# A change to a kernel

A Trainium2 kernel in raw Bass. Each change is traced through the code before it is run; then its result is given, and at the end why.

## The inputs

The reference program's inputs, by name, type and shape:

~~~text
x: float32 [6250, 160]
src: int32 [206250]
dst: int32 [206250]
edge_attr_16: float32 [206250, 16]
edge_attr_4: float32 [206250, 4]
edge_attr_64: float32 [206250, 64]
L0_gnn_gamma_s: float32 [64]
L0_gnn_beta_s: float32 [64]
L0_gnn_gamma_v: float32 [32]
L0_gnn_Ws_src: float32 [64, 64]
L0_gnn_Wv_src: float32 [32, 32]
L0_gnn_Ws_dst: float32 [64, 64]
L0_gnn_Wv_dst: float32 [32, 32]
L0_gnn_W_rbf: float32 [16, 224]
L0_gnn_W_alpha: float32 [96, 64]
L0_gnn_alpha_dot: float32 [1, 4, 16]
L0_gnn_Ws_val: float32 [96, 64]
L0_gnn_Wv_val: float32 [128, 32]
L0_gnn_Wg: float32 [64, 32]
L0_gnn_w2_ss: float32 [64]
L0_gnn_w2_sv: float32 [64]
L0_gnn_w2_vs: float32 [32]
L0_gnn_w2_vv0: float32 [32]
L0_gnn_w2_vv1: float32 [32]
L0_gnn_Ws_vlin: float32 [96, 64]
L0_gnn_Wv_vlin: float32 [128, 32]
L0_gnn_Wps: float32 [64, 64]
L0_gnn_Wpv: float32 [32, 32]
L1_gnn_si_w0: float32 [64, 64]
L1_gnn_si_w1: float32 [32, 32]
L1_gnn_lin1_w0: float32 [64, 64]
L1_gnn_lin1_w1: float32 [32, 32]
L1_gnn_tp_weight: float32 [64, 224]
L1_gnn_lin2_w0: float32 [96, 64]
L1_gnn_lin2_w1: float32 [96, 32]
~~~

## The kernel

This version passes the check below. Parts that the changes do not touch are left out, as marked.

~~~python
from contextlib import ExitStack
import concourse.bass as bass
from concourse import mybir
import numpy as np
ALU = mybir.AluOpType
ACT = mybir.ActivationFunctionType
AX = mybir.AxisListType.X
F32 = mybir.dt.float32
I32 = mybir.dt.int32
P = 128
NODES = 6250
EDGES = 206250
CS, CV, H, AS, AV, NB = 64, 32, 4, 16, 8, 16
V3 = 3 * CV
C = CS + V3
BLOCKS = -(-NODES // P)
SUPER = -(-EDGES // 512) + (-(-EDGES // 512)) % 2
STEPS = SUPER + BLOCKS - 1
SCANG = -(-SUPER * 4 // P)
SCANT = SCANG * P
WY = 224
BIG = 1.5e38
FAR = 1 << 20
EPS = 1e-5
STEPS += STEPS % 2
PACK = [
    ("ident", 128, 128), ("ones", 128, 128), ("iota", 128, 128), ("count", 128, STEPS), ("sidx", 128, 4),
    ("ts0", 64, 128), ("tv0", 96, 192), ("gamma_s", 64, 1), ("beta_s", 64, 1), ("gamma_v", 96, 1),
    ("wy", 64, WY), ("m1_0", 128, 200), ("m1_1", 128, 96), ("m1_2", 96, 96), ("val_t", 64, 128),
    ("wg", 64, 32), ("adot", 128, 72), ("m2_0", 128, 96), ("m2_1", 128, 96), ("m2_2", 128, 96),
    ("r2_0", 128, 1), ("r2_1", 128, 1), ("r2_2", 128, 1), ("k1_0", 128, 1), ("k1_1", 128, 1),
    ("k2_0", 128, 1), ("k2_1", 128, 1), ("k2_2", 128, 1), ("wps", 64, 64), ("wpv", 96, 96),
    ("ts1", 64, 128), ("tv1", 96, 192), ("tp", 128, 224),
    ("l2s", 96, 64), ("l2v", 96, 32),
]
PLACE, PACKW = {}, 0
for _name, _rows, _cols in PACK:
    PLACE[_name] = (_rows, PACKW, _cols)
    PACKW += _cols
class At:
    def __init__(self, n, turn, place, size):
        self.n, self.turn, self.place, self.size = n, turn, place, size
        self.quarter, self.slot4 = turn * (size // 4) + place // 4, place % 4
        self.half, self.slot = turn * (size // 2) + place // 2, place % 2
# ... lines 45 to 47 left out
    def inside(self, count):
        return not isinstance(self.n, int) or 0 <= self.n < count
def loop(eng, body, first, last, count, size=8):
    lo = 8
    hi = (count - 8) // size * size
    for m in range(first, lo):
        body(At(m, m // size, m % size, size))
    with eng.Fori(lo // size, hi // size) as i:
        for u in range(size):
            body(At(size * i + u, i, u, size))
    for m in range(hi, last):
        body(At(m, m // size, m % size, size))
def wait(eng, sem, value):
    if not isinstance(value, int) or value > 0:
        eng.wait_ge(sem, value)
def gnn(nc, io):
# ... lines 64 to 67 left out
    with ExitStack() as top:
# ... lines 69 to 74 left out
        psum = top.enter_context(nc.psum_tensor("psum", [P, 8, 512], F32))
# ... lines 76 to 78 left out
        def w(name):
            rows, at, cols = PLACE[name]
            return pack[0:rows, at:at + cols]
# ... lines 82 to 95 left out
def constants(nc, g):
    w, io, pack = g["w"], g["io"], g["pack"]
    scaled = [("m1_0", "k1_0", None), ("m1_1", "k1_1", None), ("m2_0", "k2_0", "r2_0"), ("m2_1", "k2_1", "r2_1"),
# ... lines 99 to 101 left out
    with ExitStack() as ctx:
# ... lines 103 to 113 left out
        loaded = ctx.enter_context(nc.semaphore("const_loaded"))
        chain = ctx.enter_context(nc.semaphore("const_chain"))
        summed = ctx.enter_context(nc.semaphore("const_summed"))
        with nc.Block() as block:
            @block.sync
            def _(sp):
# ... lines 120 to 122 left out
                sp.dma_start(yraw[:, :, :], io["yall"]).then_inc(loaded, 16)
            @block.vector
            def _(dve):
# ... lines 126 to 137 left out
                for name, const, factor in scaled:
                    if factor:
                        ins = dve.tensor_scalar(w(name), w(name), w(const), w(factor), ALU.mult, ALU.mult)
                    else:
                        ins = dve.tensor_scalar(w(name), w(name), w(const), None, ALU.mult)
                for name, const in plain:
                    ins = dve.tensor_scalar(w(name), w(name), const, None, ALU.mult)
                dots_of = w("adot").rearrange("p (h a) -> p h a", a=18)[:, :, 0:AS]
                link(dve.tensor_scalar(dots_of, dots_of, 0.8, None, ALU.mult))
                at = PLACE["tp"][1]
                for a, b, const in ((128, 160, 2 ** -0.5), (160, 192, 0.5), (192, 224, 3 ** -0.5)):
                    ins = dve.tensor_scalar(pack[:, at + a:at + b], pack[:, at + a:at + b], const, None, ALU.mult)
                link(ins)
                dve.wait_ge(summed, 1)
                dve.tensor_scalar(w("m1_0")[:, 136:168], g["banks"][1][:, 0:32], w("k1_0"), None, ALU.mult)
# ... lines 153 to 167 left out
            def _(pe):
# ... lines 169 to 172 left out
                ins.then_inc(summed, 1)
def node_tables(nc, g, tag, values, ts, tv, scales, outputs, base):
    w, banks = g["w"], g["banks"]
    with ExitStack() as ctx:
        def sb(name, shape):
            return ctx.enter_context(nc.sbuf_tensor(f"{tag}_{name}", shape, F32))
        def sem(name):
            return ctx.enter_context(nc.semaphore(f"{tag}_{name}"))
        width = outputs[0].shape[1]
        turn = width - CS
        row = [sb(f"row{u}", [P, C]) for u in range(2)]
        feat = [sb(f"feat{u}", [P, 2, P]) for u in range(2)]
        out = [sb(f"out{u}", [P, 2, width]) for u in range(2)]
        picked, turned, kept, mapped, summed, added = (sem(x) for x in ("picked", "turned", "kept", "mapped", "summed", "added"))
        stored = [sem("stored0"), sem("stored1")]
        b_t, b_s, b_v = banks[0:2], banks[2:4], banks[4:6]
        with nc.Block() as block:
            @block.vector
            def _(dve):
                def body(m):
# ... lines 193 to 200 left out
                    if t.inside(BLOCKS):
# ... lines 202 to 206 left out
                        ins.then_inc(summed, 1)
# ... lines 208 to 212 left out
                loop(dve, body, -1, BLOCKS, BLOCKS)
            @block.tensor
            def _(pe):
                def body(m):
                    t = m + 1
                    if t.inside(BLOCKS):
                        pe.wait_ge(picked, t.n + 1)
                        wait(pe, kept, t.n - 1)
# ... lines 221 to 223 left out
                    if t.inside(BLOCKS):
                        pe.wait_ge(kept, t.n + 1)
                        wait(pe, summed if base is None else added, t.n - 1)
# ... lines 227 to 229 left out
                loop(pe, body, -1, BLOCKS, BLOCKS)
            @block.scalar
            def _(act):
                def body(t):
                    act.wait_ge(turned, t.n + 1)
                    wait(act, mapped, t.n - 1)
                    if scales:
                        act.activation(feat[t.slot][0:CS, 0, :], b_t[t.slot][0:CS, 0:P], ACT.Identity,
                                       bias=w(scales[1]), scale=w(scales[0]))
                        act.activation(feat[t.slot][0:V3, 1, :], b_t[t.slot][0:V3, P:2 * P], ACT.Identity,
                                       scale=w(scales[2])).then_inc(kept, 1)
                    else:
                        act.activation(feat[t.slot][0:CS, 0, :], b_t[t.slot][0:CS, 0:P], ACT.Copy)
                        act.activation(feat[t.slot][0:V3, 1, :], b_t[t.slot][0:V3, P:2 * P], ACT.Copy).then_inc(kept, 1)
                loop(act, body, 0, BLOCKS, BLOCKS)
            @block.sync
            def _(sp):
                def body(t):
                    sp.wait_ge(summed, t.n + 1)
# ... lines 249 to 251 left out
                loop(sp, body, 0, BLOCKS, BLOCKS)
                sp.wait_ge(stored[0], 16 * len(outputs) * ((BLOCKS + 1) // 2))
                sp.wait_ge(stored[1], 16 * len(outputs) * (BLOCKS // 2))
def normalise(nc, g, tag, groups, out):
    with ExitStack() as ctx:
# ... lines 257 to 263 left out
        chain = ctx.enter_context(nc.semaphore(f"{tag}_chain"))
        rooted = ctx.enter_context(nc.semaphore(f"{tag}_rooted"))
        varied = ctx.enter_context(nc.semaphore(f"{tag}_varied"))
        with nc.Block() as block:
            @block.vector
            def _(dve):
# ... lines 270 to 274 left out
                for n, (src, lo, hi, divisor, centre) in enumerate(groups):
                    width = hi - lo
                    spread = [P, BLOCKS, width]
                    if centre:
                        link(dve.tensor_reduce(mean[:, :], src[:, :, lo:hi], AX, ALU.add))
                        link(dve.tensor_scalar(mean1[:, :], mean[:, :], 1.0 / width, None, ALU.mult))
                        link(dve.tensor_tensor(out[:, :, lo:hi], src[:, :, lo:hi],
                                               mean1[:, :].unsqueeze(2).to_broadcast(spread), ALU.subtract))
                        src = out
                    link(dve.tensor_tensor(square[:, :, lo:hi], src[:, :, lo:hi], src[:, :, lo:hi], ALU.mult))
                    link(dve.tensor_reduce(var[:, :], square[:, :, lo:hi], AX, ALU.add))
                    link(dve.tensor_scalar(var1[:, :], var[:, :], 1.0 / divisor, EPS, ALU.mult, ALU.add))
# ... lines 287 to 289 left out
                    link(dve.tensor_tensor(out[:, :, lo:hi], src[:, :, lo:hi],
                                           inv[:, :].unsqueeze(2).to_broadcast(spread), ALU.mult))
# ... lines 292 to 302 left out
def attention_edges(nc, g):
    w, psum, banks, io = g["w"], g["psum"], g["banks"], g["io"]
    with ExitStack() as ctx:
        def sb(name, shape, dt=F32):
            return ctx.enter_context(nc.sbuf_tensor(f"ae_{name}", shape, dt))
        def sem(name):
            return ctx.enter_context(nc.semaphore(f"ae_{name}"))
        idx = [sb(f"idx{u}", [P, 8], I32) for u in range(4)]
        y_early = [sb(f"y_early{u}", [P, 4, 6]) for u in range(4)]
        y_late = [sb(f"y_late{u}", [P, 4, 6]) for u in range(4)]
# ... lines 313 to 320 stand in the diff
        first = [sb(f"first{u}", [P, 4, 352]) for u in range(2)]
        mapped = [sb(f"mapped{u}", [P, 4, 200]) for u in range(2)]
        spare = g["nodes"][:, :, :].rearrange("p b c -> p (b c)")
        gated = [spare[:, 1664 * u:1664 * u + 1664].rearrange("p (k b c) -> p k b c", k=4, c=CV) for u in range(4)]
        second = [sb(f"second{u}", [P, 4, 256]) for u in range(2)]
        scored, bent = sb("scored", [P, 4, 72]), sb("bent", [P, 4, CV])
        logit = [sb(f"logit{u}", [P, 16]) for u in range(2)]
        path2 = sb("path2", [P, 4, V3])
        values = [sb(f"values{u}", [P, 4, P]) for u in range(2)]
        hout = [sb(f"hout{u}", [P, 4, C]) for u in range(4)]
        first_t = [sb(f"first_t{b}", [P, 512]) for b in range(3)]
        second_t = [sb(f"second_t{b}", [P, 512]) for b in range(3)]
        idx_in, early_in, late_in, rin_in, gathered = ([sem(f"{x}{u}") for u in range(4)] for x in (
# ... lines 334 to 347 stand in the diff
        minus = banks[7][:, 0:384].rearrange("p (k x c) -> p k x c", k=4, x=3)
        ya = banks[7][:, 384:404].rearrange("p (k j) -> p k j", k=4)
        yb = banks[7][:, 404:424].rearrange("p (k j) -> p k j", k=4)
        yc = banks[7][:, 424:436].rearrange("p (k j) -> p k j", k=4)
        adot = banks[7][:, 436:508]
        def comps(x):
            return x.rearrange("p k (x c) -> p k x c", c=CV)
        def last(x, count):
            return min(x, count * SUPER) if isinstance(x, int) else x
        with nc.Block() as block:
            @block.sync
            def _(sp):
# ... lines 360 to 366 stand in the diff
                        wait(sp, gathered[t.slot4], 128 * t.quarter)
                        sp.dma_start(idx[t.slot4][:, :], io["eidx"][t.n]).then_inc(idx_in[t.slot4], 16)
                    t = m + 2
                    if t.inside(SUPER):
                        wait(sp, yb_done, t.n - 3)
                        sp.dma_start(y_early[t.slot4][:, :, :].rearrange("p k j -> p (k j)"), io["ey6"][t.n])\
                            .then_inc(early_in[t.slot4], 16)
                    t = m + -1
                    if t.inside(SUPER):
                        wait(sp, yc_done, t.n - 3)
                        wait(sp, scaled, t.n - 3)
                        sp.dma_start(y_late[t.slot4][:, :, :].rearrange("p k j -> p (k j)"), io["ey6"][t.n])\
                            .then_inc(late_in[t.slot4], 16)
# ... lines 380 to 384 left out
                loop(sp, body, -6, SUPER + 5, SUPER, 4)
# ... lines 386 to 388 left out
            def _(pool):
                def body(t):
                    pool.wait_ge(idx_in[t.slot4], 16 * (t.quarter + 1))
                    wait(pool, summed, t.n - 3)
# ... lines 393 to 400 left out
                loop(pool, body, 0, SUPER, SUPER, 4)
            @block.vector
            def _(dve):
# ... lines 404 to 406 left out
                three = [P, 4, 3, CV]
                def cyclic(y5, d):
                    return y5[:, :, d:d + 3].unsqueeze(3).to_broadcast(three)
                def body(m):
                    t = m
                    if t.inside(SUPER):
                        v = comps(msg[:, :, CS:C])
                        dve.wait_ge(summed, t.n + 1)
                        dve.wait_ge(ya_done, t.n + 1)
                        wait(dve, cross_done, t.n)
                        wait(dve, dot_done, t.n)
                        wait(dve, rest_done, t.n - 2)
                        for d, out in enumerate((diag[:, :, :, :], plus[:, :, :, :], minus)):
                            ins = dve.tensor_tensor(out, v, cyclic(ya, d), ALU.mult)
                        ins.then_inc(outer_done, 1)
                    t = m + -2
                    if t.inside(SUPER):
                        dve.wait_ge(mapped_kept, 2 * t.n + 2)
                        wait(dve, scaled, t.n - 3)
                        wait(dve, outer2_done, t.n - 3)
                        dve.tensor_tensor(gated[t.slot4][:, :, 0:8:2, :], comps(mapped[t.slot][:, :, 72:200]),
                                          gated[t.slot4][:, :, 12:13, :].to_broadcast([P, 4, 4, CV]), ALU.mult)\
                            .then_inc(gate_done, 1)
                    t = m
                    if t.inside(SUPER):
                        dve.wait_ge(outer_done, t.n + 1)
                        wait(dve, first_done, t.n)
                        dve.tensor_tensor(cross[:, :, 2::-2, :], plus[:, :, 0:2, :], minus[:, :, 1:3, :], ALU.subtract)
                        dve.tensor_tensor(cross[:, :, 1, :], plus[:, :, 2, :], minus[:, :, 0, :], ALU.subtract).then_inc(cross_done, 1)
                    t = m + 1
                    if t.inside(SUPER):
# ... lines 438 to 465 stand in the diff
                        dve.wait_ge(gate_done, t.n + 1)
                        dve.wait_ge(yb_done, t.n + 1)
                        wait(dve, rest_done, t.n)
                        dve.wait_ge(cross_done, last(t.n + 3, 1))
                        dve.wait_ge(dot_done, last(t.n + 3, 1))
                        for d, out in enumerate((diag[:, :, 0:3, :], plus[:, :, :, :], minus)):
                            dve.tensor_tensor(out, here[:, :, 0:6:2, :], cyclic(yb, d), ALU.mult)
                        dve.wait_ge(yy_kept, t.n + 1)
# ... lines 474 to 489 stand in the diff
                        wait(dve, first_done, t.n)
                        wait(dve, outer_done, t.n)
                        dve.tensor_tensor(msg[:, :, :], gsrc[t.slot4][:, :, :], gdst[t.slot4][:, :, :], ALU.add).then_inc(summed, 1)
                    t = m + -2
                    if t.inside(SUPER):
                        rest = second[t.slot]
                        dve.wait_ge(outer2_done, t.n + 1)
                        wait(dve, pe_turned2, 3 * t.n - 3)
                        dve.wait_ge(first_done, last(t.n + 3, 1))
                        dve.tensor_tensor(gated[t.slot4][:, :, 9:12:2, :], plus[:, :, 0:2, :], minus[:, :, 1:3, :],
# ... lines 500 to 505 stand in the diff
                        dve.wait_ge(yc_done, t.n + 1)
                        wait(dve, values_done, t.n)
                        dve.tensor_tensor(comps(path2[:, :, :]),
                                          values[t.slot][:, :, V3:P].unsqueeze(2).to_broadcast(three),
                                          yc.unsqueeze(3).to_broadcast(three), ALU.mult).then_inc(path2_done, 1)
                    t = m + -2
                    if t.inside(SUPER):
                        wait(dve, logit_done, t.n)
                        dve.tensor_tensor(scored[:, :, :], mapped[t.slot][:, :, 0:72], adot.unsqueeze(1).to_broadcast([P, 4, 72]),
                                          ALU.mult).then_inc(scored_done, 1)
                        dve.wait_ge(rest_done, t.n + 1)
                        dve.tensor_tensor(second[t.slot][:, :, 224:256], dot[:, :, :], bent[:, :, :], ALU.add).then_inc(bent_done, 1)
                    t = m + -4
                    if t.inside(SUPER):
                        dve.wait_ge(path2_done, t.n + 1)
# ... lines 521 to 523 left out
                    if t.inside(SUPER):
                        dve.wait_ge(scored_done, t.n + 1)
                        wait(dve, logit_kept, t.n - 1)
                        dve.tensor_reduce(logit[t.slot][:, :], scored[:, :, :].rearrange("p k (h a) -> p (k h) a", a=18), AX, ALU.add)\
                            .then_inc(logit_done, 1)
                loop(dve, body, -1, SUPER + 4, SUPER, 4)
            @block.tensor
            def _(pe):
                def turn(t, b):
                    lo, rows = P * b, V3 if b == 2 else P
                    for k in range(4):
                        ins = pe.transpose(b_t[b % 2][0:rows, P * k:P * k + P], first[t.slot][:, k, lo:lo + rows], w("ident"))
# ... lines 536 to 544 left out
                def maps(t, half):
                    wait(pe, mapped_kept, 2 * t.n + half)
                    for i in range(2):
                        e = slice(P * (2 * half + i), P * (2 * half + i) + P)
                        pe.matmul(b_m[:, i, 0:200], first_t[0][:, e], w("m1_0"), start=True, stop=False)
                        pe.matmul(b_m[:, i, 200:296], first_t[1][:, e], w("m1_1"), start=False, stop=False)
                        ins = pe.matmul(b_m[:, i, 168:264], first_t[2][0:V3, e], w("m1_2"), start=False, stop=True)
                    ins.then_inc(pe_mapped, 1)
                def values_of(t, half):
                    wait(pe, values_kept, 2 * t.n + half)
# ... lines 555 to 560 left out
                def body(m):
                    t = m + -1
                    if t.inside(SUPER):
                        pe.wait_ge(first_done, t.n + 1)
                        wait(pe, kept2, 3 * t.n - 7)
                        turn(t, 0)
                    t = m + -4
                    if t.inside(SUPER):
                        pe.wait_ge(kept2, 3 * t.n + 3)
                        values_of(t, 0)
                    t = m + -1
                    if t.inside(SUPER):
                        wait(pe, kept2, 3 * t.n - 6)
                        turn(t, 1)
                        pe.wait_ge(kept, 3 * t.n + 1)
# ... lines 576 to 580 left out
                    if t.inside(SUPER):
                        pe.wait_ge(kept, 3 * t.n + 3)
                        maps(t, 0)
                    t = m + -3
                    if t.inside(SUPER):
                        pe.wait_ge(bent_done, t.n + 1)
                        pe.wait_ge(scaled, t.n + 1)
                        pe.wait_ge(kept, last(3 * t.n + 8, 3))
# ... lines 589 to 599 stand in the diff
                        pe.wait_ge(kept, last(3 * t.n + 9, 3))
                        turn2(t, 1)
                    t = m + -1
                    if t.inside(SUPER):
                        maps(t, 1)
                    t = m + -3
                    if t.inside(SUPER):
                        pe.wait_ge(kept2, 3 * t.n + 1)
                        turn2(t, 2)
                loop(pe, body, -1, SUPER + 4, SUPER, 4)
            @block.scalar
            def _(act):
                def keep_maps(t, half):
# ... lines 613 to 615 left out
                    act.activation(gated[t.slot4][:, ks, 8:13:2, :], comps(b_m[:, :, 72:168]), ACT.Sigmoid)
                    act.activation(mapped[t.slot][:, ks, 72:200], b_m[:, :, 168:296], ACT.Copy).then_inc(mapped_kept, 1)
                def keep1(t, b):
                    rows = V3 if b == 2 else P
                    act.wait_ge(pe_turned, 3 * t.n + b + 1)
                    act.activation(first_t[b][0:rows, :], b_t[b % 2][0:rows, :], ACT.Copy).then_inc(kept, 1)
                def keep2(t, b):
                    act.wait_ge(pe_turned2, 3 * t.n + b + 1)
                    act.activation(second_t[b][:, :], b_t[(b + 1) % 2][:, :], ACT.Copy).then_inc(kept2, 1)
                def keep_values(t, half):
# ... lines 626 to 628 left out
                    act.activation(hout[t.slot4][:, ks, 0:CS], b_h[:, :, P:192], ACT.Copy).then_inc(values_kept, 1)
                def body(m):
# ... lines 631 to 635 left out
                    if t.inside(SUPER):
                        wait(act, values_done, t.n - 1)
                        wait(act, stored[t.slot4], 16 * t.quarter)
# ... lines 639 to 653 left out
                    if t.inside(SUPER):
# ... lines 655 to 657 left out
                        act.activation(g["alpha"][:, bass.ds(4 * t.n, 4), :].rearrange("p k h -> p (k h)"), logit[t.slot][:, :], ACT.Copy)\
                            .then_inc(logit_kept, 1)
                    t = m + -1
                    if t.inside(SUPER):
                        wait(act, outer2_done, t.n - 1)
                        act.activation(yy[t.slot][:, :], g["yy"][:, bass.ds(4 * t.n, 4)], ACT.Copy).then_inc(yy_kept, 1)
# ... lines 664 to 669 stand in the diff
                        act.wait_ge(late_in[t.slot4], 16 * (t.quarter + 1))
                        wait(act, pe_turned2, 3 * t.n - 3)
                        for k in range(4):
                            ins = act.activation(second[t.slot][:, k, 32:224].rearrange("p (b c) -> p b c", c=CV), gated[t.slot4][:, k, 0:12:2, :],
                                                 ACT.Identity, scale=y_late[t.slot4][:, k, 0:1])
                        ins.then_inc(scaled, 1)
                    t = m + -3
                    if t.inside(SUPER):
                        keep2(t, 2)
# ... lines 679 to 685 stand in the diff
        def sb(name, shape, dt=F32):
            return ctx.enter_context(nc.sbuf_tensor(f"sm_{name}", shape, dt))
        def sem(name):
            return ctx.enter_context(nc.semaphore(f"sm_{name}"))
        logit = sb("logit", [P, H, SCANT])
        forward = sb("forward", [P, H, SCANT])
# ... lines 692 to 699 left out
        loaded, turned, kept, chain, ended, swapped, carried, returned, shifted, exped, back, back_kept = (
            sem(x) for x in ("loaded", "turned", "kept", "chain", "ended", "swapped", "carried", "returned",
# ... lines 702 to 704 left out
        with nc.Block() as block:
# ... lines 706 to 710 left out
            def _(pe):
                for n, (h, j, cnt) in enumerate(groups):
                    wait(pe, kept, n - 3)
# ... lines 714 to 730 left out
            def _(act):
                for n, (h, j, cnt) in enumerate(groups):
                    act.wait_ge(turned, n + 1)
                    act.activation(logit[:, h, 512 * j:512 * j + P * cnt], banks[n % 4][:, 0:P * cnt], ACT.Copy).then_inc(kept, 1)
# ... lines 735 to 742 left out
            def _(dve):
# ... lines 744 to 753 left out
                link(dve.tensor_scalar(gate[:, :, :], gate[:, :, :], 2 * BIG, -BIG, ALU.mult, ALU.add))
                link(dve.tensor_reduce(whole[:, :], gate[:, :, :], AX, ALU.min))
                link(dve.tensor_copy(whole4[:, :, :], whole[:, :].unsqueeze(2).to_broadcast([P, 2, H])))
                dve.wait_ge(kept, len(groups))
# ... lines 758 to 775 left out
def step_loads(sp, at, table, free, loads):
    s = sp.value_load(table[0:1, bass.ds(at.n, 1)], min_val=0, max_val=SUPER - 1)
    for sem, value in free:
        wait(sp, sem, value)
    for out, src, sem in loads:
        sp.dma_start(out, src[bass.ds(s, 1)].rearrange("a p c -> (a p) c")).then_inc(sem, 16)
def attention_aggregate(nc, g):
    w, banks, io, agg = g["w"], g["banks"], g["io"], g["agg"]
    W = C + H
    with ExitStack() as ctx:
        def sb(name, shape, dt=F32):
            return ctx.enter_context(nc.sbuf_tensor(f"ag_{name}", shape, dt))
        def sem(name):
            return ctx.enter_context(nc.semaphore(f"ag_{name}"))
# ... lines 790 to 794 left out
        loaded = [sem(f"loaded{u}") for u in range(8)]
        nodes_in, zeroed, hot_done, weighted, ex_done, summed, added = (sem(x) for x in (
            "nodes_in", "zeroed", "hot_done", "weighted", "ex_done", "summed", "added"))
        iota = banks[4][:, 0:P]
        with nc.Block() as block:
# ... lines 800 to 809 left out
            def _(pool):
                def body(t):
# ... lines 812 to 814 left out
                    wait(pool, summed, t.n - 3)
# ... lines 816 to 819 left out
                    pool.tensor_tensor(exval[t.slot4][:, :, CS:C].rearrange("p k (x c) -> p k x c", c=AV),
                                       val[t.slot8][:, :, CS:C].rearrange("p k (x c) -> p k x c", c=AV),
                                       wide[t.slot4][:, :, :].unsqueeze(3).to_broadcast([P, 4, 3 * H, AV]), ALU.mult)\
                        .then_inc(weighted, 1)
                loop(pool, body, 0, STEPS, STEPS)
            @block.scalar
            def _(act):
                def body(t):
                    s = act.value_load(g["step_s"][0:1, bass.ds(t.n, 1)], min_val=0, max_val=SUPER - 1)
                    ex = g["alpha"][:, bass.ds(4 * s, 4), :]
                    wait(act, weighted, t.n - 3)
                    wait(act, summed, t.n - 3)
# ... lines 832 to 836 left out
            def _(dve):
# ... lines 838 to 840 left out
                def body(m):
                    t = m
                    if t.inside(STEPS):
                        dve.wait_ge(loaded[t.slot8], 32 * (t.eighth + 1))
                        wait(dve, summed, t.n - 3)
# ... lines 846 to 850 left out
                    if t.inside(STEPS):
                        b = dve.value_load(g["step_b"][0:1, bass.ds(t.n, 1)], min_val=0, max_val=BLOCKS - 1)
                        there = agg[:, bass.ds(b, 1), :].rearrange("p a c -> p (a c)")
                        dve.wait_ge(summed, t.n + 1)
# ... lines 855 to 858 left out
            def _(pe):
                def body(t):
                    pe.wait_ge(hot_done, t.n + 1)
                    pe.wait_ge(weighted, t.n + 1)
# ... lines 863 to 867 left out
                    ins.then_inc(summed, 1)
                loop(pe, body, 0, STEPS, STEPS)
def node_update(nc, g, tag, columns, pick, chunks, base, factor):
    w, banks = g["w"], g["banks"]
    with ExitStack() as ctx:
        row = [ctx.enter_context(nc.sbuf_tensor(f"{tag}_row{u}", [P, columns], F32)) for u in range(2)]
        feat = [ctx.enter_context(nc.sbuf_tensor(f"{tag}_feat{u}", [P, len(chunks), P], F32)) for u in range(2)]
        picked, turned, kept, mapped, added = (ctx.enter_context(nc.semaphore(f"{tag}_{x}")) for x in (
# ... lines 876 to 878 left out
        with nc.Block() as block:
            @block.vector
            def _(dve):
                def body(m):
# ... lines 883 to 887 left out
                    if t.inside(BLOCKS):
                        there = base[:, bass.ds(t.n, 1), :].rearrange("p a c -> p (a c)")
                        dve.wait_ge(mapped, t.n + 1)
                        dve.scalar_tensor_tensor(there, there, factor, b_o[t.slot][:, 0:C], ALU.mult, ALU.add).then_inc(added, 1)
                loop(dve, body, -1, BLOCKS, BLOCKS)
            @block.tensor
            def _(pe):
                def body(m):
                    t = m + 1
                    if t.inside(BLOCKS):
                        pe.wait_ge(picked, t.n + 1)
                        wait(pe, kept, t.n - 1)
# ... lines 900 to 903 left out
                    if t.inside(BLOCKS):
                        pe.wait_ge(kept, t.n + 1)
# ... lines 906 to 912 left out
            def _(act):
                def body(t):
                    act.wait_ge(turned, t.n + 1)
                    wait(act, mapped, t.n - 1)
                    act.activation(feat[t.slot][0:tall, :, :].rearrange("p i q -> p (i q)"), b_t[t.slot][0:tall, 0:P * len(chunks)],
                                   ACT.Copy).then_inc(kept, 1)
                loop(act, body, 0, BLOCKS, BLOCKS)
def attention_output(nc, g):
    agg, nodes = g["agg"], g["nodes"]
    with ExitStack() as ctx:
        den = ctx.enter_context(nc.sbuf_tensor("den", [P, BLOCKS, H], F32))
        rden = ctx.enter_context(nc.sbuf_tensor("rden", [P, BLOCKS, H], F32))
        chain = ctx.enter_context(nc.semaphore("den_chain"))
# ... lines 926 to 944 left out
def conv_edges(nc, g):
    w, psum, banks, io, agg = g["w"], g["psum"], g["banks"], g["io"], g["agg"]
    WW = 224
    with ExitStack() as ctx:
        def sb(name, shape, dt=F32):
            return ctx.enter_context(nc.sbuf_tensor(f"ce_{name}", shape, dt))
        def sem(name):
            return ctx.enter_context(nc.semaphore(f"ce_{name}"))
# ... lines 953 to 964 left out
        cross, dot = sb("cross", [P, 4, 3, CV]), sb("dot", [P, 4, CV])
        loaded, gathered = ([sem(f"{x}{u}") for u in range(8)] for x in ("loaded", "gathered"))
        may_gather, zeroed, raw_done, outer_done, cross_done, plain_done, turned_y, dot_done, prod_done = (sem(x) for x in (
            "may_gather", "zeroed", "raw_done", "outer_done", "cross_done", "plain_done", "turned_y", "dot_done", "prod_done"))
        scaled, weights, summed, added = (sem(x) for x in ("scaled", "weights", "summed", "added"))
        b_w = [psum[:, 2 * u:2 * u + 2, :].rearrange("p b (k c) -> p (b k) c", k=2)[:, :, 0:WW] for u in range(2)]
# ... lines 971 to 974 left out
        def comps(x):
            return x.rearrange("p k (x c) -> p k x c", c=CV)
        with nc.Block() as block:
# ... lines 978 to 986 left out
            def _(pool):
                def body(t):
                    pool.wait_ge(loaded[t.slot8], 48 * (t.eighth + 1))
                    wait(pool, outer_done, t.n - 7)
# ... lines 991 to 997 left out
            def _(dve):
# ... lines 999 to 1001 left out
                three = [P, 4, 3, CV]
                def body(m):
                    t = m
                    if t.inside(STEPS):
                        here, bank = node[t.slot8], b_w[t.slot]
                        dve.wait_ge(gathered[t.slot8], 64 * (t.eighth + 1))
                        dve.wait_ge(weights, t.n + 1)
                        wait(dve, scaled, t.n - 1)
                        dve.tensor_tensor(raw[t.slot][:, :, 96:WW].rearrange("p k (a c) -> p k a c", a=2),
                                          bank[:, :, 0:P].rearrange("p k (a c) -> p k a c", a=2),
                                          here[:, :, 0:CS].unsqueeze(2).to_broadcast([P, 4, 2, CS]), ALU.mult)
                        dve.tensor_tensor(comps(raw[t.slot][:, :, 0:96]), bank[:, :, P:160].unsqueeze(2).to_broadcast(three),
                                          comps(here[:, :, CS:C]), ALU.mult).then_inc(raw_done, 1)
                        dve.wait_ge(turned_y, t.n + 1)
                        wait(dve, cross_done, t.n)
                        wait(dve, dot_done, t.n)
                        for d, out in enumerate((diag[:, :, :, :], plus[:, :, :, :], minus)):
                            ins = dve.tensor_tensor(out, comps(here[:, :, CS:C]),
                                                    yp[t.slot][:, :, 1 + d:4 + d].unsqueeze(3).to_broadcast(three), ALU.mult)
                        ins.then_inc(outer_done, 1)
                    t = m + -2
                    if t.inside(STEPS):
                        b = dve.value_load(g["step_b"][0:1, bass.ds(t.n, 1)], min_val=0, max_val=BLOCKS - 1)
                        there = agg[:, bass.ds(b, 1), :].rearrange("p a c -> p (a c)")
                        dve.wait_ge(summed, t.n + 1)
# ... lines 1027 to 1029 left out
                    if t.inside(STEPS):
                        dve.wait_ge(outer_done, t.n + 1)
                        wait(dve, prod_done, t.n)
                        dve.tensor_tensor(cross[:, :, 2::-2, :], plus[:, :, 0:2, :], minus[:, :, 1:3, :], ALU.subtract)
                        dve.tensor_tensor(cross[:, :, 1, :], plus[:, :, 2, :], minus[:, :, 0, :], ALU.subtract).then_inc(cross_done, 1)
                        dve.tensor_reduce(dot[:, :, :], diag[:, :, :, :].rearrange("p k x c -> p k c x"), AX, ALU.add).then_inc(dot_done, 1)
                    t = m + 1
                    if t.inside(STEPS):
                        dve.wait_ge(loaded[t.slot8], 48 * (t.eighth + 1))
                        wait(dve, outer_done, t.n - 1)
                        dve.tensor_copy(yp[t.slot], y[t.slot8][:, :, :]).then_inc(turned_y, 1)
                        wait(dve, summed, t.n - 3)
                        dve.scalar_tensor_tensor(plain[t.slot4][:, :, :], iota.unsqueeze(1).to_broadcast([P, 4, P]),
                                                 g["block128"][:, bass.ds(t.n, 1)],
                                                 idx[t.slot8][:, 4:8].unsqueeze(2).to_broadcast([P, 4, P]), ALU.add, ALU.is_equal)\
                            .then_inc(plain_done, 1)
                    t = m
                    if t.inside(STEPS):
                        bank, out = b_w[t.slot], prod[t.slot]
                        dve.wait_ge(cross_done, t.n + 1)
                        wait(dve, summed, t.n - 1)
                        dve.tensor_tensor(out[:, :, 192:480].rearrange("p k (x c) -> p k x c", x=3)[:, :, :, CS:96],
                                          bank[:, :, 160:192].unsqueeze(2).to_broadcast(three), cross[:, :, :, :], ALU.mult)
                        dve.wait_ge(dot_done, t.n + 1)
                        dve.tensor_tensor(out[:, :, 160:192], bank[:, :, 192:WW], dot[:, :, :], ALU.mult).then_inc(prod_done, 1)
                loop(dve, body, -1, STEPS + 2, STEPS)
            @block.scalar
            def _(act):
                def body(t):
                    act.wait_ge(raw_done, t.n + 1)
                    act.wait_ge(loaded[t.slot8], 48 * (t.eighth + 1))
                    wait(act, summed, t.n - 1)
                    for k in range(4):
                        act.activation(prod[t.slot][:, k, 0:160], raw[t.slot][:, k, 0:160], ACT.Identity, scale=y[t.slot8][:, k, 0:1])
                        for x in range(3):
                            ins = act.activation(prod[t.slot][:, k, 192 + 96 * x:256 + 96 * x], raw[t.slot][:, k, 160:WW], ACT.Identity,
                                                 scale=y[t.slot8][:, k, x + 1:x + 2])
                    ins.then_inc(scaled, 1)
                loop(act, body, 0, STEPS, STEPS)
            @block.tensor
            def _(pe):
                def body(m):
                    t = m + -1
                    if t.inside(STEPS):
                        pe.wait_ge(plain_done, t.n + 1)
                        pe.wait_ge(scaled, t.n + 1)
# ... lines 1076 to 1083 left out
                        ins.then_inc(summed, 1)
                    t = m + 1
                    if t.inside(STEPS):
                        pe.wait_ge(loaded[t.slot8], 48 * (t.eighth + 1))
                        wait(pe, prod_done, t.n - 1)
                        for k in (0, 2, 1, 3):
                            q, e = CS * (k // 2), P * (k % 2)
                            ins = pe.matmul(b_w[t.slot][:, k, :], query[t.slot8][q:q + CS, e:e + P], w("tp")[q:q + CS, :],
                                            start=True, stop=True)
                        ins.then_inc(weights, 1)
                loop(pe, body, -1, STEPS + 1, STEPS)
def conv_output(nc, g):
# ... lines 1096 to 1101 left out
    with nc.semaphore("out_stored") as stored:
# ... lines 1103 to 1107 left out
def component_major(a):
    return np.concatenate([a[..., :CS], a[..., CS:].reshape(*a.shape[:-1], CV, 3).swapaxes(-1, -2).reshape(*a.shape[:-1], V3)], -1)
def lay_pack(i):
    W = {name: np.zeros((rows, cols), np.float32) for name, rows, cols in PACK}
    L0 = {k[7:]: np.asarray(v) for k, v in i.items() if k.startswith("L0_gnn_")}
    L1 = {k[7:]: np.asarray(v) for k, v in i.items() if k.startswith("L1_gnn_")}
    W["ident"][:] = np.eye(P)
    W["ones"][:] = 1
    W["iota"][:] = np.arange(P)
    W["count"][:] = np.arange(STEPS)
    W["sidx"][:] = np.arange(4 * P).reshape(4, P).T
    W["ts0"][:, :CS], W["ts0"][:, CS:] = L0["Ws_src"], L0["Ws_dst"]
    W["ts1"][:, :CS], W["ts1"][:, CS:] = L1["lin1_w0"], L1["si_w0"]
# ... lines 1121 to 1128 stand in the diff
    W["m1_0"][0:96, 72:136], W["m1_0"][96:128, 168:200] = val, vval[96:128]
    for h in range(H):
        W["m1_0"][0:96, 18 * h:18 * h + AS] = L0["W_alpha"][:, AS * h:AS * h + AS]
        W["adot"][:, 18 * h:18 * h + AS], W["adot"][:, 18 * h + AS], W["adot"][:, 18 * h + AS + 1] = L0["alpha_dot"][0, h], 1, -1
    W["m1_1"][0:32, 0:32], W["m1_1"][32:64, 32:64], W["m1_1"][64:128, 64:96] = vval[96:128], vval[96:128], vval[0:64]
    W["val_t"][:, 0:96] = val.T
    W["wg"][:] = L0["Wg"]
# ... lines 1136 to 1140 left out
    W["r2_0"][:, 0] = np.concatenate([L0["w2_vv1"], np.tile(L0["w2_vs"], 3)])
    W["r2_1"][:, 0] = np.concatenate([L0["w2_vs"], L0["w2_ss"], L0["w2_vv0"]])
    W["r2_2"][:, 0] = np.concatenate([L0["w2_sv"][0:32], L0["w2_vv1"], L0["w2_sv"][32:64], L0["w2_vv1"]])
# ... lines 1144 to 1147 left out
    for x in range(3):
# ... lines 1149 to 1152 left out
        W["m1_2"][r, r] = vval[64:96]
# ... lines 1154 to 1159 left out
    out = np.zeros((P, PACKW), np.float32)
    for name, (rows, at, cols) in PLACE.items():
        out[0:rows, at:at + cols] = W[name].reshape(rows, cols)
    return out
def lay_inputs(i):
    E = SUPER * 512
    x = component_major(np.asarray(i["x"]))
    x = np.pad(x, ((0, BLOCKS * P - NODES), (0, 0))).reshape(BLOCKS, P, C).transpose(1, 0, 2)
    src = np.pad(np.asarray(i["src"]), (0, E - EDGES))
    dst_all = np.pad(np.asarray(i["dst"]), (0, SCANT * P - EDGES), constant_values=NODES)
    dst = dst_all[:E]
    both = np.stack([src.reshape(SUPER, 4, P), dst.reshape(SUPER, 4, P)], 1)
    eidx = both.transpose(0, 3, 1, 2).reshape(SUPER, P, 8)
    far = np.array([FAR], dst.dtype)
    sdst = np.concatenate([far, dst[512::512], np.repeat(far, 512 - SUPER)]).reshape(4, P).T
    no = np.array([-1], dst.dtype)
# ... lines 1176 to 1190 stand in the diff
    import concourse.bacc as _bacc
    from concourse import mybir as _mybir
    from concourse.bass_utils import run_bass_kernel_spmd as _run
    nc = _bacc.Bacc("TRN2", target_bir_lowering=False, num_devices=1)
    arrays, io = {}, {}
    for name, a in lay_inputs(inputs).items():
        a = _np.ascontiguousarray(a)
        arrays[f"in_{name}"] = a
        io[name] = nc.dram_tensor(f"in_{name}", a.shape, _mybir.dt.from_np(a.dtype), kind="ExternalInput").ap()
# ... lines 1200 to 1203 left out
    got = got.transpose(1, 0, 2).reshape(BLOCKS * P, C)[:NODES]
    return _np.concatenate([got[:, :CS], got[:, CS:].reshape(NODES, 3, CV).swapaxes(1, 2).reshape(NODES, V3)], 1)
~~~

## The check

Each version is built for the chip and then run in the instruction-level simulator with its race detector on. The run must end, and the outputs must be finite and agree with the reference within bounds. A version can fail by a data race, a semaphore race, a deadlock, NaN or inf, wrong values, a read of memory that it has not written, or a refusal by the build. The simulator fills memory that was never written with NaN and refuses most reads of bytes that still belong to an earlier tile. The race detector takes semaphore waits and drains, with what follows from them, as order. Queue order serves between TensorE's matmuls and transposes, except in the row-tile case below; on another engine it does not order a compute instruction's write after an earlier compute instruction's read, whatever the distance. It also counts as data races, when nothing orders them, two engines on one PSUM bank and 32-partition quadrant, reads included; two matmuls from different row tiles of one tiling mode into one bank and quadrant; and two Pool instructions in which different Q7 cores both read or both write the same 16 partitions, the cores being counted from each operand's start partition. A wait on an engine's compute instruction covers its earlier compute instructions. Most reads of SBUF or PSUM bytes last written under another tensor's name are refused, padding included.

## Change 1, to the kernel above

~~~diff
--- before.py
+++ after.py
@@ -313,8 +313,7 @@
         yy = [sb(f"yy{u}", [P, 4]) for u in range(2)]
         gsrc = [sb(f"gsrc{u}", [P, 4, C]) for u in range(4)]
         gdst = [sb(f"gdst{u}", [P, 4, C]) for u in range(4)]
-        rin = [sb(f"rin{u}", [64, 512]) for u in range(4)]
-        rbfy = [sb(f"rbfy{u}", [64, 256]) for u in range(2)]
+        rin = [sb(f"rin{u}", [64, 256]) for u in range(4)]
         msg = sb("msg", [P, 4, C])
         diag, plus = sb("diag", [P, 4, 3, CV]), sb("plus", [P, 4, 3, CV])
         cross, dot = sb("cross", [P, 4, 3, CV]), sb("dot", [P, 4, CV])
@@ -334,14 +333,14 @@
             "idx_in", "early_in", "late_in", "rin_in", "gathered"))
         stored = [sem(f"stored{u}") for u in range(4)]
         filled, may_gather = sem("filled"), sem("may_gather")
-        ya_done, yb_done, yc_done, summed, spread, outer_done, cross_done, dot_done, first_done = (sem(x) for x in (
-            "ya_done", "yb_done", "yc_done", "summed", "spread", "outer_done", "cross_done", "dot_done", "first_done"))
+        ya_done, yb_done, yc_done, summed, outer_done, cross_done, dot_done, first_done = (sem(x) for x in (
+            "ya_done", "yb_done", "yc_done", "summed", "outer_done", "cross_done", "dot_done", "first_done"))
         gate_done, outer2_done, bent_done, rest_done, scored_done, logit_done, path2_done, values_done = (sem(x) for x in (
             "gate_done", "outer2_done", "bent_done", "rest_done", "scored_done", "logit_done", "path2_done", "values_done"))
         pe_weights, pe_turned, pe_mapped, pe_turned2, pe_values = (sem(x) for x in (
             "pe_weights", "pe_turned", "pe_mapped", "pe_turned2", "pe_values"))
-        kept, mapped_kept, scaled, kept2, values_kept, yy_kept, logit_kept = (sem(x) for x in (
-            "kept", "mapped_kept", "scaled", "kept2", "values_kept", "yy_kept", "logit_kept"))
+        weighted, kept, mapped_kept, scaled, kept2, values_kept, yy_kept, logit_kept = (sem(x) for x in (
+            "weighted", "kept", "mapped_kept", "scaled", "kept2", "values_kept", "yy_kept", "logit_kept"))
         b_w = psum[:, 0:2, :].rearrange("p b (k c) -> p (b k) c", c=256)[:, :, 0:WY]
         b_t, b_m = banks[2:4], psum[:, 4:6, :]
         b_h = banks[6].rearrange("p (k c) -> p k c", c=256)
@@ -360,7 +359,7 @@
                 def body(m):
                     t = m + 4
                     if t.inside(SUPER):
-                        wait(sp, spread, t.n - 3)
+                        wait(sp, pe_weights, t.n - 3)
                         sp.dma_start(rin[t.slot4][:, :], io["rin"][t.n]).then_inc(rin_in[t.slot4], 16)
                     t = m + 6
                     if t.inside(SUPER):
@@ -438,28 +437,29 @@
                         dve.wait_ge(early_in[t.slot4], 16 * (t.quarter + 1))
                         wait(dve, outer_done, t.n)
                         dve.tensor_copy(ya, y_early[t.slot4][:, :, 1:6]).then_inc(ya_done, 1)
-                        dve.wait_ge(rin_in[t.slot4], 16 * (t.quarter + 1))
-                        wait(dve, pe_weights, t.n - 1)
-                        dve.tensor_tensor(rbfy[t.slot][:, :], rin[t.slot4][:, 0:256], rin[t.slot4][:, 256:512], ALU.mult)\
-                            .then_inc(spread, 1)
+                    t = m + -4
+                    if t.inside(SUPER):
+                        dve.wait_ge(late_in[t.slot4], 16 * (t.quarter + 1))
+                        wait(dve, path2_done, t.n)
+                        dve.tensor_copy(yc, y_late[t.slot4][:, :, 2:5]).then_inc(yc_done, 1)
                     t = m
                     if t.inside(SUPER):
                         out = first[t.slot]
                         wait(dve, bent_done, t.n - 2)
                         dve.tensor_reduce(dot[:, :, :], diag[:, :, :, :].rearrange("p k x c -> p k c x"), AX, ALU.add)\
                             .then_inc(dot_done, 1)
-                        dve.wait_ge(pe_weights, t.n + 1)
+                        dve.wait_ge(weighted, t.n + 1)
                         wait(dve, pe_turned, 3 * t.n - 3)
                         dve.tensor_tensor(out[:, :, 0:384 - P].rearrange("p k (a c) -> p k a c", c=CS)[:, :, 0:4:3, :],
-                                          b_w[:, :, 0:P].rearrange("p k (a c) -> p k a c", a=2),
+                                          b_w[:, :, 32:160].rearrange("p k (a c) -> p k a c", a=2),
                                           msg[:, :, 0:CS].unsqueeze(2).to_broadcast([P, 4, 2, CS]), ALU.mult)
-                        dve.tensor_tensor(comps(out[:, :, 256:352]), b_w[:, :, 192:224].unsqueeze(2).to_broadcast(three),
+                        dve.tensor_tensor(comps(out[:, :, 256:352]), b_w[:, :, 0:32].unsqueeze(2).to_broadcast(three),
                                           comps(msg[:, :, CS:C]), ALU.mult)
                         dve.wait_ge(cross_done, t.n + 1)
-                        dve.tensor_tensor(comps(out[:, :, 96:192]), b_w[:, :, 160:192].unsqueeze(2).to_broadcast(three),
+                        dve.tensor_tensor(comps(out[:, :, 96:192]), b_w[:, :, 192:224].unsqueeze(2).to_broadcast(three),
                                           cross[:, :, :, :], ALU.mult)
                         dve.wait_ge(dot_done, t.n + 1)
-                        dve.tensor_tensor(out[:, :, CS:96], b_w[:, :, P:160], dot[:, :, :], ALU.mult).then_inc(first_done, 1)
+                        dve.tensor_tensor(out[:, :, CS:96], b_w[:, :, 160:192], dot[:, :, :], ALU.mult).then_inc(first_done, 1)
                     t = m + -2
                     if t.inside(SUPER):
                         here = gated[t.slot4]
@@ -474,16 +474,6 @@
                         wait(dve, bent_done, t.n)
                         dve.tensor_tensor(bent[:, :, :], here[:, :, 6, :], yy[t.slot][:, :].unsqueeze(2).to_broadcast([P, 4, CV]),
                                           ALU.mult).then_inc(outer2_done, 1)
-                    t = m + -1
-                    if t.inside(SUPER):
-                        dve.wait_ge(early_in[t.slot4], 16 * (t.quarter + 1))
-                        wait(dve, outer2_done, t.n)
-                        dve.tensor_copy(yb, y_early[t.slot4][:, :, 1:6]).then_inc(yb_done, 1)
-                    t = m + -4
-                    if t.inside(SUPER):
-                        dve.wait_ge(late_in[t.slot4], 16 * (t.quarter + 1))
-                        wait(dve, path2_done, t.n)
-                        dve.tensor_copy(yc, y_late[t.slot4][:, :, 2:5]).then_inc(yc_done, 1)
                     t = m + 1
                     if t.inside(SUPER):
                         dve.wait_ge(gathered[t.slot4], 128 * (t.quarter + 1))
@@ -500,6 +490,11 @@
                                           ALU.subtract)
                         dve.tensor_tensor(rest[:, :, 0:CV], plus[:, :, 2, :], minus[:, :, 0, :], ALU.subtract)
                         dve.tensor_reduce(dot[:, :, :], diag[:, :, :, :].rearrange("p k x c -> p k c x"), AX, ALU.add).then_inc(rest_done, 1)
+                    t = m + -1
+                    if t.inside(SUPER):
+                        dve.wait_ge(early_in[t.slot4], 16 * (t.quarter + 1))
+                        wait(dve, outer2_done, t.n)
+                        dve.tensor_copy(yb, y_early[t.slot4][:, :, 1:6]).then_inc(yb_done, 1)
                     t = m + -4
                     if t.inside(SUPER):
                         dve.wait_ge(values_kept, 2 * t.n + 2)
@@ -589,11 +584,11 @@
                         turn2(t, 0)
                     t = m + 1
                     if t.inside(SUPER):
-                        pe.wait_ge(spread, t.n + 1)
+                        pe.wait_ge(rin_in[t.slot4], 16 * (t.quarter + 1))
                         wait(pe, first_done, t.n)
                         for k in (0, 2, 1, 3):
                             q, e = 32 * (k // 2), P * (k % 2)
-                            ins = pe.matmul(b_w[:, k, :], rbfy[t.slot][q:q + 32, e:e + P], w("wy")[q:q + 32, :], start=True, stop=True)
+                            ins = pe.matmul(b_w[:, k, :], rin[t.slot4][q:q + 32, e:e + P], w("wy")[q:q + 32, :], start=True, stop=True)
                         ins.then_inc(pe_weights, 1)
                     t = m + -3
                     if t.inside(SUPER):
@@ -664,6 +659,13 @@
                     t = m + -3
                     if t.inside(SUPER):
                         keep2(t, 1)
+                    t = m + 1
+                    if t.inside(SUPER):
+                        act.wait_ge(pe_weights, t.n + 1)
+                        act.wait_ge(early_in[t.slot4], 16 * (t.quarter + 1))
+                        for k in range(4):
+                            ins = act.activation(b_w[:, k, 0:96], b_w[:, k, 0:96], ACT.Identity, scale=y_early[t.slot4][:, k, 0:1])
+                        ins.then_inc(weighted, 1)
                     t = m + -2
                     if t.inside(SUPER):
                         act.wait_ge(gate_done, t.n + 1)
@@ -679,7 +681,7 @@
                     t = m + -1
                     if t.inside(SUPER):
                         keep_maps(t, 1)
-                loop(act, body, 0, SUPER + 4, SUPER, 4)
+                loop(act, body, -1, SUPER + 4, SUPER, 4)
 def segment_softmax(nc, g):
     w, banks, io, alpha = g["w"], g["banks"], g["io"], g["alpha"]
     with ExitStack() as ctx:
@@ -1121,8 +1123,7 @@
     rbf = L0["W_rbf"]
     ss, sv, vs, vv0, vv1 = rbf[:, :64], rbf[:, 64:128], rbf[:, 128:160], rbf[:, 160:192], rbf[:, 192:224]
     for lo in (0, 32):
-        W["wy"][lo:lo + 16, 0:64], W["wy"][lo:lo + 16, 192:224] = ss, vs
-        W["wy"][lo + 16:lo + 32, 64:128], W["wy"][lo + 16:lo + 32, 128:160], W["wy"][lo + 16:lo + 32, 160:192] = sv, vv0, vv1
+        W["wy"][lo:lo + 16] = np.concatenate([vs, ss, sv, vv0, vv1], 1)
     for name in ("gamma_s", "beta_s"):
         W[name][:, 0] = L0[name]
     val, vval = L0["Ws_val"], L0["Wv_val"]
@@ -1176,15 +1177,12 @@
     dst3 = np.stack([dst_all, np.concatenate([no, dst_all[:-1]]), np.concatenate([dst_all[1:], no])]).reshape(3, P, SCANT)
     y = np.pad(np.asarray(i["edge_attr_4"]), ((0, E - EDGES), (0, 0))).reshape(SUPER, 512, 4)
     ey6 = y.reshape(SUPER, 4, P, 4)[..., [0, 1, 2, 3, 1, 2]].transpose(0, 2, 1, 3).reshape(SUPER, P, 24)
-    rbf = np.pad(np.asarray(i["edge_attr_16"]), ((0, E - EDGES), (0, 0))).reshape(SUPER, 2, 256, 16).transpose(0, 1, 3, 2)
-    y0 = np.broadcast_to(y[:, :, 0].reshape(SUPER, 2, 1, 256), rbf.shape)
-    left = np.concatenate([rbf, rbf], 2).reshape(SUPER, 64, 256)
-    right = np.concatenate([y0, np.ones_like(rbf)], 2).reshape(SUPER, 64, 256)
+    rbf = np.pad(np.asarray(i["edge_attr_16"]), ((0, E - EDGES), (0, 16))).reshape(SUPER, 2, 256, 32).transpose(0, 1, 3, 2)
     query = np.pad(np.asarray(i["edge_attr_64"]), ((0, E - EDGES), (0, 0))).reshape(SUPER, 2, 256, 64)
     query = query.transpose(0, 1, 3, 2).reshape(SUPER, P, 256)
     return dict(
         pack=lay_pack(i), x=x, eidx=eidx, ey6=ey6, sdst=sdst, dst3=dst3,
-        rin=np.concatenate([left, right], 2), yall=y.reshape(4 * SUPER, P, 4).transpose(1, 0, 2),
+        rin=rbf.reshape(SUPER, 64, 256), yall=y.reshape(4 * SUPER, P, 4).transpose(1, 0, 2),
         query=query)
 def kernel(**inputs):
     import numpy as _np
~~~

### Trace

1. The diff, in order.
 - SBUF: `rin` shrinks from [64,512] to [64,256] (4 slots); `rbfy` goes.
 - Semaphores: `spread` goes, `weighted` arrives.
 - sync: the `rin` load waits on `pe_weights` at t-3 instead of `spread`.
 - vector: the `rbfy` product goes. The `yc` copy (bank 7, columns 424:436) moves up, before the first-path block. That block waits on `weighted` and reads new `b_w` columns. The `yb` copy (bank 7, 404:424) moves down, after the `rest_done` block.
 - tensor: the weight matmul waits on `rin_in` and reads `rin`.
 - scalar: four in-place activations on `b_w[:, k, 0:96]` (banks 0 and 1), scaled by `y_early[..., 0:1]`; the loop starts at -1.
 - host: `wy` is relaid, and `rin` becomes the zero-padded rbf.

2. Shapes and host layout. `edge_attr_16` is padded to (E,32), reshaped to (SUPER,2,256,32), transposed to (SUPER,2,32,256) and flattened to 64 by 256, which matches `rin`. Row q+j with q=32*(k//2) and column e+p with e=128*(k%2) give edge 256*(k//2)+128*(k%2)+p = 128k+p. `ey6` puts edge 128k+p at partition p, group k, so `y_early[:, k, 0:1]` is y0 of the same edge. Rows 16 to 31 of each half are zeros in both `rin` and `wy`, whose 64 by 224 array starts as `np.zeros`. All 64 rows that the DMA fills are the ones the matmul reads, so nothing unwritten enters.

3. Does every column keep its meaning? The new `wy` is [vs 0:32, ss 32:96, sv 96:160, vv0 160:192, vv1 192:224], 224 in all. Before, y0 multiplied the rows feeding ss and vs, and ones the rows feeding sv, vv0 and vv1. Now 0:96 covers exactly vs and ss. Readers: 32:160 split as a=2 gives ss and sv, formerly 0:128. `b_w[:, :, 0:32]` gives vs, formerly 192:224. The cross product takes 192:224, vv1, formerly 160:192. The dot product takes 160:192, vv0, formerly 128:160. The scale is per output partition, hence per edge, so applying it after the matmul changes only rounding.

4. Operand legality. The activation reads and writes fp32 PSUM from ScalarE, which the Trainium skill's PSUM page allows for 4-byte dtypes. The scale is a [128,1] fp32 SBUF pointer, the form `y_late[t.slot4][:, k, 0:1]` already has. Input and output patterns are identical, so each element replaces itself; the four k's are disjoint 96-column runs. The matmul operands start at partitions 0 or 32 on both sides. k 0,1 (row tile 0) lie in bank 0 and k 2,3 (row tile 32) in bank 1, so row tiles do not share a bank within a step.

5. Can two engines meet in banks 0 and 1? The tensor writer for t runs after `wait(pe, first_done, t.n)`, so after the vector read for t-1. Scalar runs after `act.wait_ge(pe_weights, t.n + 1)`, placed on k=3, the last matmul. Vector reads after `dve.wait_ge(weighted, t.n + 1)`, placed on the last of four activations, which covers the earlier ones. For t=0 the values are: `pe_weights` 1, `weighted` 1, `first_done` 1, then the matmul of t=1. For t=9: 10, 10, 10. Scalar's access for t precedes tensor's for t+1 through `weighted` and then `first_done`. The chain is a ring with one holder at a time.

6. `rin` reuse. Slot t%4 was last read by the matmul of t-4, whose count is t-3: exactly `wait(sp, pe_weights, t.n - 3)`. For t=4 the wait is 1; for t=8 it is 5. `rin_in[slot]` is waited at 16*(quarter+1) by tensor, and its next increment is issued only after that matmul finished, so no second DMA can fill the count.

7. `y_early` gains a scalar reader, yet the sync wait is still only `wait(sp, yb_done, t.n - 3)`. Can the DMA for t overwrite slot t%4 while the activation for t-4 reads it? `yb` of t-4 is issued in vector body m=t-3. The first-path block of t-4 ran in body t-4 and had already passed its wait on `weighted` at t-3. So `yb_done` at t-3 follows the activation. The same chain puts scalar's `early_in` wait before the slot's next increment. Numbers: for t=4, `yb` of 0 in body 1 follows `weighted` 1 in body 0.

8. What did the removed block's waits carry? It waited `rin_in` and `pe_weights` at t-1. Tensor now waits on `rin_in` itself. On vector, `weighted` at t+1 implies `pe_weights` at t+1, so the ordering that the old `dve.wait_ge(pe_weights, t.n + 1)` gave remains. Tensor lost `spread`, but its `first_done` wait at t covers a later vector point, body t-1 past the old product.

9. The moved copies. `yc` of m-4 waits `path2_done` at m-4, met by path2 of m-5 in body m-1, and `late_in`, loaded by sync body m-3. Path2 of m-4 still comes later in the body behind `yc_done`. `yb` of m-1 waits `outer2_done` at m-1, met by outer2 of m-2 earlier in the same body; its consumer, outer2 of m-1, stands in body m+1. The next reads and writes keep their semaphore waits, and only vector touches the printed bank 7 views inside the loop.

10. Deadlock: scalar body m blocks on the weights of m+1 before its `scaled` and `keep2(t, 2)` parts. Does tensor body m need those first? Before its weights it needs `scaled` for m-3 (scalar body m-1), `kept2` through m-4 (scalar body m-1), `mapped_kept` 2(m-1) (body m-1's last `keep_maps`), and `kept` up to 3m. The `keep1` calls stand in lines left out, but every printed section after the new block excludes them, so they come earlier. It also needs `first_done` m+1: vector body m reaches that with `weighted` for m (scalar body m-1), `mapped_kept` 2m-2 (body m-1) and `pe_turned` 3m-3 (tensor body m-1). No edge returns to scalar body m's tail. Conversely `keep2(t, 1)` before the block needs `turn2(m-3, 1)`, after tensor's weights, which do not need scalar beyond `keep1`.

11. The sync side of that cycle. Early data for m+1 is loaded in sync body m-1, waiting `yb` of m-3 (vector body m-2). The `rin` load in sync body s waits for weights of s, made in tensor body s-1, needing early data for s-1 loaded in body s-3. Both point backwards.

12. Ends. At m=-1 scalar has only t=0 inside: it waits `pe_weights` 1, given by tensor body -1, whose `first_done` wait is 0. The other printed sections have t of -2 or less and are skipped. At m=SUPER-1 the guard stops the new block, so `weighted` ends at SUPER, as does its reader. Some guards of the scalar body are in lines left out; the loop already ran to SUPER+3, where t=m is outside as well.

13. Weighing. Values, bank ownership, slot reuse and progress all close on printed lines. The riskiest new access is scalar's read of `y_early` against the sync reload; `dve.wait_ge(weighted, t.n + 1)`, standing before `yb` in vector order, closes it. The expected result is a pass, with the unprinted scalar lines as the remaining doubt.

Verdict before the run: it passes the check (chance of passing: 90 in 100).

### Result

The version passed the check. It also gave the right result on a Trainium2 chip.

## Why change 1 passed

A near version failed with a data race:

~~~text
PsumBankConflict: PSUM bank conflict (core 0): PE WRITE(psum) and the earlier PE WRITE(psum) both use PSUM bank 0, partitions 0-31, and nothing orders them: the earlier instruction is PE instruction #202 and engine PE is only synchronized with PE instructions through #201. PSUM collision: two Tensor Engine matmuls from different row tiles (stationary operands at SBUF partitions 0 and 32, tiling mode 32x128) write the same PSUM bank quadrant (partitions 0-127 and 0-127) without ordering. The PE array runs different row tiles of one tiling mode concurrently; on trn2 this is NRT error 1004 (PSUM_COLLISION) at 4 or more fp32 columns per matmul and silently wrong sums at 1-2 columns.
[cut]
~~~

From that version to this one (the hunks that bear on the fault; 2 others are left out):

~~~diff
--- before.py
+++ after.py
@@ -314,5 +314,5 @@
         gsrc = [sb(f"gsrc{u}", [P, 4, C]) for u in range(4)]
         gdst = [sb(f"gdst{u}", [P, 4, C]) for u in range(4)]
-        rin = [sb(f"rin{u}", [P, P]) for u in range(4)]
+        rin = [sb(f"rin{u}", [64, 256]) for u in range(4)]
         msg = sb("msg", [P, 4, C])
         diag, plus = sb("diag", [P, 4, 3, CV]), sb("plus", [P, 4, 3, CV])
@@ -587,7 +587,7 @@
                         pe.wait_ge(rin_in[t.slot4], 16 * (t.quarter + 1))
                         wait(pe, first_done, t.n)
-                        for k in range(4):
-                            q = 32 * k
-                            ins = pe.matmul(b_w[:, k, :], rin[t.slot4][q:q + 32, :], w("wy")[q:q + 32, :], start=True, stop=True)
+                        for k in (0, 2, 1, 3):
+                            q, e = 32 * (k // 2), P * (k % 2)
+                            ins = pe.matmul(b_w[:, k, :], rin[t.slot4][q:q + 32, e:e + P], w("wy")[q:q + 32, :], start=True, stop=True)
                         ins.then_inc(pe_weights, 1)
                     t = m + -3
@@ -1178,10 +1178,10 @@
     y = np.pad(np.asarray(i["edge_attr_4"]), ((0, E - EDGES), (0, 0))).reshape(SUPER, 512, 4)
     ey6 = y.reshape(SUPER, 4, P, 4)[..., [0, 1, 2, 3, 1, 2]].transpose(0, 2, 1, 3).reshape(SUPER, P, 24)
-    rbf = np.pad(np.asarray(i["edge_attr_16"]), ((0, E - EDGES), (0, 16))).reshape(SUPER, 4, P, 32).transpose(0, 1, 3, 2)
+    rbf = np.pad(np.asarray(i["edge_attr_16"]), ((0, E - EDGES), (0, 16))).reshape(SUPER, 2, 256, 32).transpose(0, 1, 3, 2)
     query = np.pad(np.asarray(i["edge_attr_64"]), ((0, E - EDGES), (0, 0))).reshape(SUPER, 2, 256, 64)
     query = query.transpose(0, 1, 3, 2).reshape(SUPER, P, 256)
     return dict(
         pack=lay_pack(i), x=x, eidx=eidx, ey6=ey6, sdst=sdst, dst3=dst3,
-        rin=rbf.reshape(SUPER, P, P), yall=y.reshape(4 * SUPER, P, 4).transpose(1, 0, 2),
+        rin=rbf.reshape(SUPER, 64, 256), yall=y.reshape(4 * SUPER, P, 4).transpose(1, 0, 2),
         query=query)
 def kernel(**inputs):
~~~

The easiest place to break is the weight matmul. `b_w` is `psum[:, 0:2, :]` regrouped with c=256, so k 0 and 1 lie in bank 0 and k 2 and 3 in bank 1. `q, e = 32 * (k // 2), P * (k % 2)` gives both matmuls of bank 0 stationary rows from partition 0, and both of bank 1 rows from partition 32. Each bank thus keeps one row tile, in every step as well as within one, and the order (0, 2, 1, 3) alternates tiles over different banks.

The near version used `q = 32 * k`, with `rin` 128 rows high and the host rbf cut into four row groups. Bank 0 then took k=0 from row tile 0 and k=1 from row tile 32 with no wait between. The message reports exactly partitions 0 and 32 in bank 0, on all 128 partitions; the pair is likely k=0 and k=1 of one step.

The deciding rule is in the message and in the Trainium skill's PSUM page: different row tiles may not access one bank at the same time, and software must order them. The kernel before the change had the same `k // 2` choice on `rbfy`, which protected it.

The new scalar access in these banks is held by the ring `pe_weights`, `weighted`, `first_done`.

The trace in hindsight. Step 4 decided it: "k 0,1 (row tile 0) lie in bank 0 and k 2,3 (row tile 32) in bank 1". It says "within a step"; the map from k to row tile is fixed, so it holds across steps too.

Step 10's list of what tensor needs before its weights omits `bent_done` and the `values_kept` waits in `values_of`, 2m-8 and 2m-7 for t=m-4; where scalar calls `keep_values` is left out. That step and step 12 rest partly on left-out scalar lines. Step 11 names early data for s-1; the `ya` copy in vector body s-1 also needs that for s, loaded in sync body s-2, still backwards.

The pass settles these progress doubts for this build.

To carry over. When a change moves matmul operands to other SBUF start partitions, tabulate for each matmul its stationary start partition and its PSUM bank and quadrant. Two row tiles of one tiling mode must not reach the same bank and quadrant unless something orders them.
